# A change to a kernel

A Trainium2 kernel in raw Bass. Each change is traced through the code before it is run; then its result is given, and at the end why.

## The inputs

From the reference program:

~~~python
kernel_name = 'mk_conv_preact_d2_conv_nhwc256_r2_d50e73'
~~~

The reference program's inputs, by name, type and shape:

~~~text
x: float32 [32, 56, 56, 128]
L0_conv_qkv_weight: float32 [384, 128]
L0_conv_qkv_bias: float32 [384]
L0_conv_proj_weight: float32 [128, 128]
L0_conv_proj_bias: float32 [128]
L0_conv_rel_pos_table: float32 [169, 8]
L1_conv_w: float32 [3, 3, 128, 128]
L1_conv_pruning_mask: float32 [1152, 128]
~~~

## The kernel

This version passes the check below. Parts that the changes do not touch are left out, as marked.

~~~python
from contextlib import ExitStack
import concourse.bass as bass
from concourse import mybir
ALU = mybir.AluOpType
ACT = mybir.ActivationFunctionType
AX = mybir.AxisListType
F32 = mybir.dt.float32
F16 = mybir.dt.float16
I32 = mybir.dt.int32
RMAX = bass.bass_isa.ReduceOp.max
IMGS, H, W, C = 32, 56, 56, 128
WIN, SHIFT, HEADS = 7, 3, 8
N = WIN * WIN
HD = C // HEADS
ROWS = H // WIN
NWIN = W // WIN
WP = NWIN // 2
PAIRS = HEADS // 2
UNITS = ROWS * PAIRS
ODD = 64
QP = ODD + N
RT = WIN * W
VW = 2 * HD + 2
TAPS = 9
PLANES, KW = 4, 3
TILE_ROWS = 8
TILES = H // TILE_ROWS
TP = TILE_ROWS * W
TPAIRS = TILE_ROWS // 2
PP = TPAIRS * W
SUB = 4
SP_ = TP // SUB
PAD = W + 2
EPS = 1e-5
TINY = 1e-30
RSQRT_SEED = 0x5F3759DF
NEWTON = 3
WRAP = W - SHIFT
LAG_T, LAG_PV = 2, 3
MID, END = 0, 1
OT_AT, PROJ_AT = 7, 9
XC_AT = {2: (1, 3), 3: (3, 5), 4: (5, 6), 6: (0, 1), 8: (6, 7)}
XB_AT = {3: (1, 3), 4: (3, 6), 6: (0, 1), 12: (6, 7)}
G2_JOBS = ((6, END), (7, MID))
NORM2_AT = 9
VHI_AT, VLO_AT = 10, 12
TIN_JOBS = ((10, END), (12, END), (14, MID), (14, END), (15, MID), (17, MID), (18, END))
G1_JOBS = ((21, MID), (22, END))
NORM1_AT, HI_AT, LO_AT = 23, 24, 26
CONV_AT, CONV_STEPS = 12, 4
TOUT_LAG = 0
PLANE_ORDER = (1, 0, 2, 3)
CONV_PARTS = ((0, 2, 4), (3, 4, 5), (2, 2, 2), (6, 6, 0))
STEADY = 2
def live(i, shift=0):
    return not isinstance(i, int) or 0 <= i + shift < IMGS
def need(eng, sem, value):
    if not isinstance(value, int) or value > 0:
        eng.wait_ge(sem, value)
def misc_jobs(i):
    jobs = []
    for r in range(ROWS):
        for first, kind in ((OT_AT, "ot"), (PROJ_AT, "proj")):
            turn, u = divmod(first + PAIRS * r, UNITS)
            if live(i, -turn):
                jobs.append(((u, END), kind, r))
    for k in range(TILES):
        turn, u = tile_turned(k)
        if live(i, -1 - turn):
            jobs.append(((u, END), "tout", k))
    for shift, kind, places in ((-1, "gn2", G2_JOBS), (1, "tin", TIN_JOBS), (1, "gn1", G1_JOBS)):
        if live(i, shift):
            jobs.extend((place, kind, n) for n, place in enumerate(places))
    return sorted(jobs)
def tile_done(k):
    return divmod(CONV_AT + CONV_STEPS * (k + 1) - 1, UNITS)
def tile_turned(k):
    return divmod(CONV_AT + CONV_STEPS * (k + 1) + TOUT_LAG, UNITS)
def half_done(k):
    return divmod(CONV_AT + CONV_STEPS * (k + 1) - 2, UNITS)
def misc_number(i, kind, index):
    if isinstance(i, int):
        before, order = sum(len(misc_jobs(j)) for j in range(-1, i)), misc_jobs(i)
    else:
        order = misc_jobs(STEADY)
        before = i * len(order) + (sum(len(misc_jobs(j)) for j in range(-1, STEADY)) - STEADY * len(order))
    return before + [job[1:] for job in order].index((kind, index))
def misc_at(i, u, places=(MID, END)):
    return [job[1:] for job in misc_jobs(i if isinstance(i, int) else STEADY) if job[0][0] == u and job[0][1] in places]
def roll_pieces(rows, row0=0):
    cut = min(max(WRAP - row0, 0), rows)
    for a, b in ((0, cut), (cut, rows)):
        for c, d in ((0, WRAP), (WRAP, W)):
            if b > a:
                yield slice(a, b), slice(c, d), (row0 + a + SHIFT) % H, (c + SHIFT) % W
def build_block(nc, x, wqkv, bqkv, wproj, bproj, table, wconv, prune, ident_d, group_d, parity_d, mask_d, out):
    with ExitStack() as ctx:
        def sb(name, shape, dt=F32):
            return ctx.enter_context(nc.sbuf_tensor(name, shape, dt))
        def pb(name, shape):
            return ctx.enter_context(nc.psum_tensor(name, shape, F32))
        def sem(name):
            return ctx.enter_context(nc.semaphore(name))
        scores_ps = pb("scores_ps", [128, 2, 512])
        probsT_ps = pb("probsT_ps", [128, 512])
        attn_ps = pb("attn_ps", [128, 512])
        conv_ps = pb("conv_ps", [128, PLANES, 256])
        qkv_ps = pb("qkv_ps", [128, 512])
        misc_ps = pb("misc_ps", [128, 512])
        ident = sb("ident", [128, 128])
        group = sb("group", [128, 128])
        parity = sb("parity", [128, 2])
        three_halves, zero = sb("three_halves", [128, 1]), sb("zero", [128, 1])
        w_in = sb("w_in", [128, 4, C])
        b_in = sb("b_in", [128, 4])
        wT_hi = sb("wT_hi", [128, 4, C], F16)
        wT_lo = sb("wT_lo", [128, 4, C], F16)
        w_f = sb("w_f", [128, 4, C])
        w_max = sb("w_max", [128, 4])
        w_inv = sb("w_inv", [128, 4])
        bv2 = sb("bv2", [128, 2])
# ... lines 122 to 136 left out
        plane = sb("plane", [128, 2, PLANES, TPAIRS, W])
        plane_hi = sb("plane_hi", [128, PLANES, H // 2, PAD], F16)
        plane_lo = sb("plane_lo", [128, PLANES, H // 2, PAD], F16)
        m_1, m_sum, m_diff = sb("m_1", [128, PP]), sb("m_sum", [128, PP]), sb("m_diff", [128, PP])
        conv_y = sb("conv_y", [128, TPAIRS, 2, W])
        x_out = sb("x_out", [SP_, TILES * SUB, C])
        q = sb("q", [128, 2, NWIN, N])
        k = sb("k", [128, 2, NWIN, 2, N])
        v = sb("v", [128, 2, NWIN, PAIRS, VW])
        s_sb = sb("s_sb", [128, 4, WP, 2, N])
        s_max = sb("s_max", [128, 4, 2 * WP])
        probs = sb("probs", [128, 2, WP, 2, ODD])
        probsT = sb("probsT", [128, 2, NWIN, N])
        recip = sb("recip", [128, 2, 2 * WP, 2])
        o_sb = sb("o_sb", [128, WP, C])
        oT_hi = sb("oT_hi", [128, WIN, W], F16)
        oT_lo = sb("oT_lo", [128, WIN, W], F16)
        class Norm:
# ... lines 155 to 181 left out
        scales_ready, rel_ready = sem("scales_ready"), sem("rel_ready")
        setup_done = sem("setup_done")
        x_loaded = [sem(f"x_loaded{t}") for t in range(TILES)]
        x_stored = [sem(f"x_stored{t}") for t in range(TILES)]
        misc_ready, misc_free = sem("misc_ready"), sem("misc_free")
        qkv_ready, qkv_free = sem("qkv_ready"), sem("qkv_free")
        dve_held, pool_held = sem("dve_held"), sem("pool_held")
# ... lines 189 to 194 left out
        probsT_sb = sem("probsT_sb")
        attn_ready = sem("attn_ready")
        recip_ready = sem("recip_ready")
        attn_norm = sem("attn_norm")
        oT_hi_ready = sem("oT_hi_ready")
        xa_free = sem("xa_free")
        xc_ready = sem("xc_ready")
        tok_hi_ready, tok_lo_ready = sem("tok_hi_ready"), sem("tok_lo_ready")
# ... lines 203 to 210 left out
        out_tiles = out.rearrange("n (t a) w c -> n t (a w) c", t=TILES).rearrange("n t (s p) c -> n t p s c", p=SP_)
        def flat(t):
            return t[:].rearrange("p a b -> p (a b)")
        wc_raw = flat(x_b)[:, 0:TAPS * C].rearrange("p (t c) -> p t c", c=C)
        wc_mask = flat(x_b)[:, TAPS * C:2 * TAPS * C].rearrange("p (t c) -> p t c", c=C)
        wc_k = flat(x_c)[:, 0:TAPS * C].rearrange("p (t c) -> p t c", c=C)
        wc_clip = flat(x_c)[:, TAPS * C:2 * TAPS * C].rearrange("p (t c) -> p t c", c=C)
        wc_u = flat(x_b)[:, 0:PLANES * KW * C].rearrange("p (t c) -> p t c", c=C)
        wc_sum = flat(x_n)[:, 0:C]
        wc_neg = flat(x_n)[:, C:2 * C]
        wc_absmax = flat(x_n)[:, 2 * C:3 * C]
        wc_chmax = flat(x_c)[:, 2 * TAPS * C:(2 * TAPS + 1) * C]
# ... lines 223 to 229 left out
        def over_images(eng, body, after_first=lambda: None):
            for i in range(-1, IMGS + 2):
                body(i)
                if i == -1:
                    after_first()
        @block.sync
        def _(sp):
# ... lines 237 to 258 left out
            def body(i):
                for u in range(UNITS):
                    for kind, t in misc_at(i, u):
                        if kind == "tin" and live(i, 2):
                            sp.wait_ge(misc_ready, misc_number(i, kind, t) + 1)
                            sp.dma_start(x_in[:, t * SUB:(t + 1) * SUB, :], x_tiles[i + 2, t]).then_inc(x_loaded[t], 16)
                        if kind == "tout":
                            img = i - 1 - tile_turned(t)[0]
                            sp.wait_ge(misc_free, misc_number(i, kind, t) + 1)
                            sp.dma_start(out_tiles[img, t], x_out[:, t * SUB:(t + 1) * SUB, :]).then_inc(x_stored[t], 16)
            over_images(sp, body)
            for t in range(TILES):
                sp.wait_ge(x_stored[t], 16 * IMGS)
        @block.gpsimd
        def _(pool):
            for buf in (tok_hi, tok_lo, plane_hi, plane_lo):
                last = nc.gpsimd.memset(buf[:], 0.0)
            last.then_inc(zeroed, 1)
            pool.wait_ge(const_in, 16 * N_CONST)
            for m in range(N):
                last = nc.gpsimd.tensor_copy(rel[0:QP, :, m], rel_rev[0:QP, N - 1 - m, :])
            last.then_inc(rel_ready, 1)
            pool.wait_ge(channel_max, 1)
            nc.gpsimd.partition_all_reduce(wc_chmax, wc_absmax, 128, RMAX).then_inc(setup_pool, 1)
            def newton(gn, img):
                tt = nc.gpsimd.tensor_tensor
                done = [0]
                def then(ins):
                    done[0] += 1
                    ins.then_inc(gn.newton, 1)
                    pool.wait_ge(gn.newton, img * (4 * NEWTON + 1) + done[0])
                pool.wait_ge(gn.ready_steps, (img + 1) * 3)
                for _ in range(NEWTON):
                    then(tt(gn.t[:], gn.y[:], gn.y[:], ALU.mult))
                    then(tt(gn.t[:], gn.t[:], gn.half[:], ALU.mult))
                    then(tt(gn.t[:], gn.t[:], three_halves[:], ALU.add))
                    then(tt(gn.y[:], gn.t[:], gn.y[:], ALU.mult))
                then(tt(gn.shift[:], gn.mean[:], gn.y[:], ALU.mult))
                tt(gn.shift[:], zero[:], gn.shift[:], ALU.subtract).then_inc(gn.ready, 1)
            pool.wait_ge(setup_done, 1)
            def body(i):
                for u in range(UNITS):
                    if live(i):
                        pool.wait_ge(max_ready, i * UNITS + u + 1)
                        s = s_sb[0:QP, u % 4].rearrange("p w h m -> p (w h) m")
                        top = s_max[0:QP, u % 4].unsqueeze(2).to_broadcast((QP, 2 * WP, N))
                        nc.gpsimd.tensor_tensor(s, s, top, ALU.subtract).then_inc(sub_ready, 1)
                    for gn, jobs, shift in ((gn1, G1_JOBS, 1), (gn2, G2_JOBS, -1)):
                        if u == jobs[1][0] + 1 and live(i, shift):
                            newton(gn, i + shift)
                    t, half = divmod(u - NORM2_AT, 2)
                    if 0 <= t < TILES and live(i, -1):
                        number = (i - 1) * TILES + t
                        if half == 0:
                            if t == 0:
                                pool.wait_ge(gn2.ready, i)
                                pool.wait_ge(xc_ready, i * len(XC_AT))
                                need(pool, plane_ready, (i - 1) * TILES * 2)
                                if live(i):
                                    pool.wait_ge(tok_lo_ready, (i + 1) * ROWS)
                                pool.sem_inc(pool_held, 1)
                            y0, y1 = t * TILE_ROWS + (t > 0), min((t + 1) * TILE_ROWS + 1, H)
                            nc.gpsimd.tensor_scalar(x_n[:, 1 + y0:1 + y1, :], x_c[:, y0:y1, :], gn2.y[:], gn2.shift[:],
                                                    ALU.mult, ALU.add).then_inc(gn2.applied, 1)
                            pool.wait_ge(gn2.applied, number + 1)
                            need(pool, plane_lo_ready, ((i - 1) * TILES + max(t - 1, 0)) * 2)
                        rows = x_n[:].rearrange("p (r a) w -> p r a w", a=2)
                        d = [rows[:, t * TPAIRS + j // 2:(t + 1) * TPAIRS + j // 2, j % 2, :] for j in range(4)]
                        sums = ((d[0], d[2], ALU.subtract), (d[1], d[2], ALU.add),
                                (d[2], d[1], ALU.subtract), (d[1], d[3], ALU.subtract))
                        for j in (2 * half, 2 * half + 1):
                            last = nc.gpsimd.tensor_tensor(plane[:, t % 2, j], *sums[j])
                        last.then_inc(plane_ready, 1)
                    row = u - NORM1_AT
                    if 0 <= row < ROWS and live(i, 1):
                        if row == 0:
                            pool.wait_ge(gn1.ready, i + 2)
                            need(pool, plane_ready, i * TILES * 2)
                            pool.sem_inc(pool_held, 1)
                        for rows, cols, y0, x0 in roll_pieces(WIN, row * WIN):
                            n, m = rows.stop - rows.start, cols.stop - cols.start
                            rows = slice(1 + row * WIN + rows.start, 1 + row * WIN + rows.stop)
                            last = nc.gpsimd.tensor_scalar(x_n[:, rows, cols], x_a[:, y0:y0 + n, x0:x0 + m],
                                                           gn1.y[:], gn1.shift[:], ALU.mult, ALU.add)
                        last.then_inc(gn1.applied, 1)
            over_images(pool, body)
        @block.scalar
        def _(act):
            act.wait_ge(scales_ready, 1)
            act.wait_ge(zeroed, 1)
            def exp_unit(i, g, slot):
                act.wait_ge(sub_ready, g + 1)
                need(act, probsT_ready, g - 1)
                nc.scalar.activation(probs[0:QP, slot % 2, :, :, 0:N], s_sb[0:QP, slot % 4], ACT.Exp)\
                    .then_inc(probs_ready, 1)
            def evacuate_probsT(i, g, slot):
                act.wait_ge(probsT_ready, g + 1)
                need(act, attn_ready, g - 1)
                nc.scalar.copy(probsT[:, slot % 2], probsT_ps[:].rearrange("p (w n) -> p w n", n=ODD)[:, :, 0:N])\
                    .then_inc(probsT_sb, 1)
            def misc(i, u, place):
                for kind, t in misc_at(i, u, (place,)):
                    number = misc_number(i, kind, t)
                    if kind == "ot":
                        act.wait_ge(misc_ready, number + 1)
                        nc.scalar.copy(oT_hi[:].rearrange("p r (w c) -> p w r c", c=WIN),
                                       misc_ps[:].rearrange("p (w n) -> p w n", n=ODD)[:, :, 0:N]
                                       .rearrange("p w (r c) -> p w r c", c=WIN)).then_inc(oT_hi_ready, 1)
                    if kind == "tin":
                        act.wait_ge(misc_ready, number + 1)
                        need(act, xa_free, (i + 1) * len(XB_AT) - (t < TILES - 1))
                        need(act, gn1.applied, (i + 1) * ROWS)
                        nc.scalar.copy(flat(x_a)[:, t * TP:(t + 1) * TP].rearrange("c (s p) -> c s p", s=SUB),
                                       misc_ps[:].rearrange("c (s p) -> c s p", s=SUB)[:, :, 0:SP_])\
                            .then_inc(misc_free, 1)
                    if kind == "tout":
                        img = i - 1 - tile_turned(t)[0]
                        act.wait_ge(misc_ready, number + 1)
                        need(act, x_stored[t], 16 * img)
                        nc.scalar.copy(x_out[:, t * SUB:(t + 1) * SUB, :],
                                       misc_ps[0:SP_, :].rearrange("p (s c) -> p s c", s=SUB))\
                            .then_inc(misc_free, 1)
            def body(i):
                for u in range(UNITS):
                    if live(i, 0 if u >= 1 else -1):
                        exp_unit(i, i * UNITS + (u - 1), u - 1)
                    for t in range(TILES):
                        turn, at = half_done(t)
                        if u == at and live(i, -1 - turn):
                            number = (i - 1 - turn) * TILES + t
                            act.wait_ge(conv_half, number + 1)
                            need(act, conv_sums, number * 4)
                            nc.scalar.copy(m_1[:], conv_ps[:, 1, 0:PP]).then_inc(m1_ready, 1)
                    if live(i, 0 if u >= LAG_T else -1):
                        evacuate_probsT(i, i * UNITS + (u - LAG_T), u - LAG_T)
                    misc(i, u, MID)
                    r, j = divmod(u, PAIRS)
                    if live(i, 0 if r < ROWS - 1 else 1):
                        number, slot = (i * ROWS + (r + 1)) * 4 + j, (r + 1) % 2
                        act.wait_ge(qkv_ready, number + 1)
                        tokens = qkv_ps[:, 0:RT].rearrange("p (w n) -> p w n", n=N)
                        if j == 0:
                            last = nc.scalar.activation(q[:, slot], tokens, ACT.Identity, bias=q_bias[:], scale=q_scale[:])
                        elif j == 1:
                            for e in range(2):
                                last = nc.scalar.activation(k[:, slot, :, e, :], tokens, ACT.Identity,
                                                            bias=k_bias[:, e:e + 1], scale=k_scale[:, e:e + 1])
                        else:
                            parts = ([(0, 4, 0, 0), (0, 4, 1, 1)] if j == 2 else
                                     [(0, 4, 4, 0), (0, 3, 5, 1), (3, 1, 0, 1)])
                            vals = qkv_ps[:].rearrange("p (w a e d) -> p w a e d", w=NWIN // 2, e=2, d=HD)
                            for b, n, w0, e in parts:
                                half = slice(ODD * e, ODD * e + ODD)
                                last = nc.scalar.copy(v[half, slot, w0:w0 + n, :, e * HD:(e + 1) * HD],
                                                      vals[half, b:b + n, :, e, :])
                        last.then_inc(qkv_free, 1)
                    misc(i, u, END)
                    row = u - HI_AT
                    if 0 <= row < ROWS and live(i, 1):
                        act.wait_ge(gn1.applied, (i + 1) * ROWS + row + 1)
                        need(act, qkv_ready, (i * ROWS + row + 1) * 4)
                        nc.scalar.copy(
                            tok_hi[:, row * NWIN:(row + 1) * NWIN, 0:N].rearrange("p w (r c) -> p w r c", c=WIN),
                            x_n[:, 1 + row * WIN:1 + (row + 1) * WIN, :].rearrange("p r (w c) -> p w r c", c=WIN))\
                            .then_inc(tok_hi_ready, 1)
                    t, half = divmod(u - VHI_AT, 2)
                    if 0 <= t < TILES and live(i, -1):
                        act.wait_ge(plane_ready, ((i - 1) * TILES + t) * 2 + half + 1)
                        need(act, conv_ready, (i - 2) * TILES + t + 1)
                        two = slice(2 * half, 2 * half + 2)
                        nc.scalar.copy(plane_hi[:, two, t * TPAIRS:(t + 1) * TPAIRS, 1:W + 1], plane[:, t % 2, two])\
                            .then_inc(plane_hi_ready, 1)
                    if u in XB_AT and live(i):
                        t0, t1 = XB_AT[u]
                        copied = [tiles[1] for tiles in XC_AT.values()].index(t1) + 1
                        need(act, xc_ready, (i - 1) * len(XC_AT) + copied)
                        need(act, gn2.stat, i * (ROWS + 1) - (2 if 0 < t0 and t1 < TILES else 0))
                        nc.scalar.activation(flat(x_b)[:, t0 * TP:t1 * TP], flat(x_a)[:, t0 * TP:t1 * TP],
                                             ACT.Identity, bias=out_bias[:]).then_inc(xa_free, 1)
            over_images(act, body)
        @block.vector
        def _(dve):
            done = [0]
            def step(ins):
                done[0] += 1
                ins.then_inc(setup_v, 1)
                dve.wait_ge(setup_v, done[0])
            vec = nc.vector
            step(vec.memset(rel_rev, 0.0))
            dve.sem_inc(rel_zeroed, 1)
            for buf, value in ((v, 0.0), (probs, 0.0), (scores_ps, 0.0), (attn_ps, 1.0)):
                vec.memset(buf[:], value)
            vec.memset(three_halves[:], 1.5)
            vec.memset(zero[:], 0.0)
            step(vec.memset(ones, 1.0))
            for e in range(2):
                step(vec.memset(v[ODD * e:ODD * e + N, :, :, :, 2 * HD + e:2 * HD + e + 1], 1.0))
            dve.wait_ge(const_in, 16 * N_CONST)
            wide = (128, TAPS, C)
            by_tap = "p t c -> p c t"
# ... lines 459 to 480 left out
            dve.sem_inc(proj_scaled, 1)
            dve.wait_ge(setup_pe, 4)
            step(vec.tensor_copy(w_f[:, 3, :], misc_ps[:, 0:C]))
            step(vec.tensor_copy(wT_hi[:], w_f[:]))
            step(vec.tensor_tensor(wT_lo[:], w_f[:], wT_hi[:], ALU.subtract))
            step(vec.tensor_scalar(q_scale[:], w_max[:, 0:1], HD ** -0.5, None, ALU.mult))
            step(vec.tensor_scalar(q_bias[:], b_in[:, 0:1], HD ** -0.5, None, ALU.mult))
            step(vec.tensor_scalar(k_scale[:], parity[:], w_max[:, 1:2], None, ALU.mult))
# ... lines 489 to 539 left out
            def norm_third(gn, img, number, steps):
                dve.wait_ge(misc_ready, number + 1)
                n = [0]
                def then(ins):
                    n[0] += 1
                    ins.then_inc(gn.ready_steps, 1)
                    dve.wait_ge(gn.ready_steps, img * steps + n[0])
                vec.tensor_scalar(gn.ve[:], misc_ps[:, 0:1], EPS, None, ALU.add).then_inc(misc_free, 1)
                dve.wait_ge(misc_free, number + 1)
                then(vec.tensor_scalar(gn.half[:], gn.ve[:], -0.5, None, ALU.mult))
                then(vec.tensor_scalar(gn.t[:].bitcast(I32), gn.ve[:].bitcast(I32), 1, None, ALU.logical_shift_right))
                then(vec.tensor_scalar(gn.y[:].bitcast(I32), gn.t[:].bitcast(I32), -1.0, float(RSQRT_SEED), ALU.mult, ALU.add))
            norm_steps = 3
            def body(i):
                for u in range(UNITS):
                    n, rest = divmod(u - (LAG_PV + 2), 2)
                    if rest == 0 and live(i, 0 if n >= 0 else -1):
                        number, half = i * ROWS * 2 + n, n % 2
                        dve.wait_ge(attn_ready, (number + 1) * 2)
                        outputs = attn_ps[0:QP, 0:WP * 2 * VW].rearrange("p (a v) -> p a v", v=VW)
                        vec.reciprocal(recip[0:QP, half], outputs[:, :, 2 * HD:VW]).then_inc(recip_ready, 1)
                        dve.wait_ge(recip_ready, number + 1)
                        if half == 0 and (not isinstance(number, int) or number > 0):
                            turn = i if u >= 2 else i - 1
                            dve.wait_ge(misc_ready, misc_number(turn, "ot", (n // 2 - 1) % ROWS) + 1)
                        for pair in range(2):
                            at = (half * 2 + pair) * 2 * HD
                            last = vec.tensor_tensor(
                                o_sb[0:QP, :, at:at + 2 * HD].rearrange("p w (e d) -> p w e d", d=HD),
                                outputs.rearrange("p (w a) v -> p w a v", a=2)[:, :, pair, 0:2 * HD]
                                .rearrange("p w (e d) -> p w e d", d=HD),
                                recip[0:QP, half].rearrange("p (w a) e -> p w a e", a=2)[:, :, pair].unsqueeze(3)
                                .to_broadcast((QP, WP, 2, HD)), ALU.mult)
                        last.then_inc(attn_norm, 1)
                    turn, at = divmod(u - 1, UNITS)
                    for kind, t in misc_at(i + turn, at):
                        if kind == "ot":
                            row = (i + turn) * ROWS + (t if at >= OT_AT else t - ROWS)
                            dve.wait_ge(oT_hi_ready, row + 1)
                            vec.tensor_tensor(oT_lo[:].rearrange("p r (w c) -> p w r c", c=WIN),
                                              misc_ps[:].rearrange("p (w n) -> p w n", n=ODD)[:, :, 0:N]
                                              .rearrange("p w (r c) -> p w r c", c=WIN),
                                              oT_hi[:].rearrange("p r (w c) -> p w r c", c=WIN), ALU.subtract)\
                                .then_inc(misc_free, 1)
                    if live(i):
                        g = i * UNITS + u
                        dve.wait_ge(scores_ready, g + 1)
# ... lines 587 to 680 left out
            def channel_scales():
                dve.wait_ge(setup_pe, 5)
                step(vec.tensor_copy(wc_scale[:], conv_ps[:, 0, 0:1]))
            over_images(dve, body, channel_scales)
        @block.tensor
        def _(pe):
# ... lines 687 to 700 left out
            def three(out_ps, pairs_of_parts):
                for n, (w, t) in enumerate(pairs_of_parts):
                    last = mm(out_ps, w, t, start=(n == 0), stop=(n == 2))
                return last
# ... lines 705 to 717 left out
            def turn_probs(i, u):
                g = i * UNITS + u
                pe.wait_ge(probs_ready, g + 1)
                need(pe, probsT_sb, g)
                for w in range(WP):
                    last = nc.tensor.transpose(probsT_ps[:, w * 128:w * 128 + QP],
                                               probs[0:QP, u % 2, w].rearrange("p e m -> p (e m)"), ident[0:QP, 0:QP])
                last.then_inc(probsT_ready, 1)
            def values(i, u):
                g, (r, pair) = i * UNITS + u, divmod(u, PAIRS)
                pe.wait_ge(probsT_sb, g + 1)
                if pair == 0:
                    pe.wait_ge(qkv_free, (i * ROWS + r) * 4 + 4)
                if pair % 2 == 0:
                    need(pe, attn_norm, (i * ROWS + r) * 2 + pair // 2)
                for w in range(NWIN):
                    p0, wp = ODD * (w % 2), w // 2
                    at = (wp * 2 + pair % 2) * VW
                    last = mm(attn_ps[p0:p0 + N, at:at + VW], probsT[:, u % 2, w, :], v[:, r % 2, w, pair, :],
                              start=True, stop=True)
                last.then_inc(attn_ready, 1)
            def qkv(i, u):
                r, j = divmod(u, PAIRS)
                row = (r + 1) % ROWS
                number = (i * ROWS + (r + 1)) * 4 + j
                need(pe, qkv_free, number)
                if j == 0:
                    pe.wait_ge(tok_lo_ready, i * ROWS + (r + 1) + 1)
                wins = slice(row * NWIN, (row + 1) * NWIN)
                if j < 2:
                    hi, lo = tok_hi[:, wins, 0:N], tok_lo[:, wins, 0:N]
                    last = three(qkv_ps[:, 0:RT].rearrange("p (w n) -> p w n", n=N),
                                 ((wT_hi[:, j, :], hi), (wT_hi[:, j, :], lo), (wT_lo[:, j, :], hi)))
                else:
                    runs = [(b * C, slice(0, 128), (j - 2) * 4 + b) for b in range(4)]
                    if j == 3:
                        runs[3:] = [(3 * C, slice(0, ODD), NWIN - 1), (3 * C, slice(ODD, 128), 0)]
                    for col, parts, w in runs:
                        at, width = (row * NWIN + w) * ODD, parts.stop - parts.start
                        hi, lo = (t[:].rearrange("p w n -> p (w n)")[:, at:at + width] for t in (tok_hi, tok_lo))
                        last = three(qkv_ps[parts, col:col + C],
                                     ((hi, wT_hi[:, 2, :]), (lo, wT_hi[:, 2, :]), (hi, wT_lo[:, 2, :])))
                last.then_inc(qkv_ready, 1)
            def misc(i, u, kind, t):
                number = misc_number(i, kind, t)
                need(pe, misc_free, number)
                if kind == "tin":
                    pe.wait_ge(x_loaded[t], (i + 2) * 16)
                    for s in range(SUB):
                        last = nc.tensor.transpose(misc_ps[:, s * 128:s * 128 + SP_], x_in[:, t * SUB + s, :],
                                                   ident[0:SP_, 0:SP_])
                if kind == "tout":
                    img = i - 1 - tile_turned(t)[0]
                    pe.wait_ge(conv_out, img * TILES + t + 1)
                    for s in range(SUB):
                        last = nc.tensor.transpose(misc_ps[0:SP_, s * C:(s + 1) * C], result[:, s * SP_:(s + 1) * SP_], ident[:])
                if kind == "ot":
                    pe.wait_ge(attn_norm, (i * ROWS + (t + 1 if u >= OT_AT else t + 1 - ROWS)) * 2)
                    for w in range(WP):
                        last = nc.tensor.transpose(misc_ps[:, w * 128:w * 128 + QP], o_sb[0:QP, w, :], ident[0:QP, 0:QP])
                if kind == "proj":
                    hi, lo = (o[:].rearrange("p r w -> p (r w)") for o in (oT_hi, oT_lo))
                    last = three(misc_ps[:, 0:RT], ((wT_hi[:, 3, :], hi), (wT_hi[:, 3, :], lo), (wT_lo[:, 3, :], hi)))
                if kind in ("gn1", "gn2"):
                    gn, img = (gn1, i + 1) if kind == "gn1" else (gn2, i - 1)
                    if t == 0:
                        pe.wait_ge(gn.mv_ready, img + 1)
                    else:
                        pe.wait_ge(gn.var_ready, (img + 1) * 3)
                    last = mm(misc_ps[:, 0:2], group[:], gn.mv[:] if t == 0 else gn.var[:], start=True, stop=True)
                last.then_inc(misc_ready, 1)
            def conv(i, u, place):
                turn = 0 if u >= CONV_AT else 1
                k, at = divmod(u + turn * UNITS - CONV_AT, CONV_STEPS)
                img = i - 1 - turn
                if k >= TILES or not live(img):
                    return
                first = sum(map(sum, CONV_PARTS[:at])) + sum(CONV_PARTS[at][:place])
                for n in range(first, first + CONV_PARTS[at][place]):
                    j, (part, dx) = PLANE_ORDER[n // (3 * KW)], divmod(n % (3 * KW), KW)
                    if n == 0:
                        need(pe, conv_sums, (img * TILES + k) * 4)
                    half, rest = divmod(n, 2 * 3 * KW)
                    if rest == 0:
                        pe.wait_ge(plane_hi_ready, (img * TILES + k) * 2 + half + 1)
                    if rest == 2 * KW:
                        pe.wait_ge(plane_lo_ready, (img * TILES + k) * 2 + half + 1)
                    w, p = ((wc_hi, plane_hi), (wc_lo, plane_hi), (wc_hi, plane_lo))[part]
                    last = mm(conv_ps[:, j, 0:PP].rearrange("p (r w) -> p r w", w=W), w[:, j * KW + dx, :],
                              p[:, j, k * TPAIRS:(k + 1) * TPAIRS, dx:dx + W],
                              start=(n % (3 * KW) == 0), stop=(n % (3 * KW) == 3 * KW - 1))
                    if n == 2 * 3 * KW - 1:
                        last.then_inc(conv_half, 1)
                    if n == PLANES * 3 * KW - 1:
                        last.then_inc(conv_ready, 1)
            def body(i):
                for u in range(UNITS):
                    if u % 2 == 0 and live(i):
                        scores(i, u)
                    conv(i, u, 0)
                    if live(i, 0 if u >= LAG_T else -1):
                        turn_probs(i if u >= LAG_T else i - 1, (u - LAG_T) % UNITS)
                    for job in misc_at(i, u, (MID,)):
                        misc(i, u, *job)
                    conv(i, u, 1)
                    late = (u - LAG_PV) % 2 == 0
                    have_values = live(i, 0 if u >= LAG_PV else -1)
                    if have_values and not late:
                        values(i if u >= LAG_PV else i - 1, (u - LAG_PV) % UNITS)
                    if live(i, 0 if u // PAIRS < ROWS - 1 else 1):
                        qkv(i, u)
                    if have_values and late:
                        values(i if u >= LAG_PV else i - 1, (u - LAG_PV) % UNITS)
                    conv(i, u, 2)
                    for job in misc_at(i, u, (END,)):
                        misc(i, u, *job)
            def channel_scales():
                pe.wait_ge(setup_done, 1)
                nc.tensor.transpose(conv_ps[:, 0, 0:C], wc_chmax, ident[:]).then_inc(setup_pe, 1)
            over_images(pe, body, channel_scales)
N_CONST = 12 + 2 * WIN
_INS = ["x", "L0_conv_qkv_weight", "L0_conv_qkv_bias", "L0_conv_proj_weight", "L0_conv_proj_bias",
# ... lines 840 to 843 left out
    ident = np.eye(C, dtype=np.float32)
# ... lines 845 to 852 left out
    for a, row in enumerate((0, ROWS - 1)):
# ... lines 854 to 858 left out
def kernel(**inputs):
# ... lines 860 to 865 left out
    for name, a in [(n, inputs[n]) for n in _INS] + list(_constants().items()):
        a = _np.ascontiguousarray(a)
        arrays[f"in_{name}_dram"] = a
        args.append(nc.dram_tensor(f"in_{name}_dram", a.shape, _mybir.dt.from_np(a.dtype), kind="ExternalInput").ap())
    args.append(nc.dram_tensor("out_0_dram", (IMGS, H, W, C), F32, kind="ExternalOutput").ap())
# ... lines 871 to 874 left out
~~~

## The check

Each version is built for the chip and then run in the instruction-level simulator with its race detector on. The run must end, and the outputs must be finite and agree with the reference within bounds. A version can fail by a data race, a semaphore race, a deadlock, NaN or inf, wrong values, a read of memory that it has not written, or a refusal by the build. The simulator fills memory that was never written with NaN and refuses most reads of bytes that still belong to an earlier tile. The race detector takes semaphore waits and drains, with what follows from them, as order. Queue order serves between TensorE's matmuls and transposes, except in the row-tile case below; on another engine it does not order a compute instruction's write after an earlier compute instruction's read, whatever the distance. It also counts as data races, when nothing orders them, two engines on one PSUM bank and 32-partition quadrant, reads included; two matmuls from different row tiles of one tiling mode into one bank and quadrant; and two Pool instructions in which different Q7 cores both read or both write the same 16 partitions, the cores being counted from each operand's start partition. A wait on an engine's compute instruction covers its earlier compute instructions. Most reads of SBUF or PSUM bytes last written under another tensor's name are refused, padding included.

## Change 1, to the kernel above

~~~diff
--- before.py
+++ after.py
@@ -1,4 +1,5 @@
 from contextlib import ExitStack
+from itertools import product
 import concourse.bass as bass
 from concourse import mybir
 ALU = mybir.AluOpType
@@ -20,7 +21,9 @@
 ODD = 64
 QP = ODD + N
 RT = WIN * W
-VW = 2 * HD + 2
+PT_SLOTS = 6
+VALUES_AT = 6
+OUT_SLOTS = 2
 TAPS = 9
 PLANES, KW = 4, 3
 TILE_ROWS = 8
@@ -36,7 +39,7 @@
 RSQRT_SEED = 0x5F3759DF
 NEWTON = 3
 WRAP = W - SHIFT
-LAG_T, LAG_PV = 2, 3
+LAG_T = 2
 MID, END = 0, 1
 OT_AT, PROJ_AT = 7, 9
 XC_AT = {2: (1, 3), 3: (3, 5), 4: (5, 6), 6: (0, 1), 8: (6, 7)}
@@ -60,7 +63,7 @@
 def misc_jobs(i):
     jobs = []
     for r in range(ROWS):
-        for first, kind in ((OT_AT, "ot"), (PROJ_AT, "proj")):
+        for first, kind in ((OT_AT, "rec"), (PROJ_AT, "proj")):
             turn, u = divmod(first + PAIRS * r, UNITS)
             if live(i, -turn):
                 jobs.append(((u, END), kind, r))
@@ -87,6 +90,13 @@
     return before + [job[1:] for job in order].index((kind, index))
 def misc_at(i, u, places=(MID, END)):
     return [job[1:] for job in misc_jobs(i if isinstance(i, int) else STEADY) if job[0][0] == u and job[0][1] in places]
+def rec_number(row):
+    img, r = divmod(row, ROWS)
+    return misc_number(img + (OT_AT + PAIRS * r) // UNITS, "rec", r)
+def row_of(i, u, first):
+    r, rest = divmod(u - first, PAIRS)
+    turn, r = divmod(r, ROWS)
+    return (i + turn) * ROWS + r if rest == 0 and live(i, turn) else None
 def roll_pieces(rows, row0=0):
     cut = min(max(WRAP - row0, 0), rows)
     for a, b in ((0, cut), (cut, rows)):
@@ -111,11 +121,11 @@
         group = sb("group", [128, 128])
         parity = sb("parity", [128, 2])
         three_halves, zero = sb("three_halves", [128, 1]), sb("zero", [128, 1])
-        w_in = sb("w_in", [128, 4, C])
         b_in = sb("b_in", [128, 4])
         wT_hi = sb("wT_hi", [128, 4, C], F16)
         wT_lo = sb("wT_lo", [128, 4, C], F16)
-        w_f = sb("w_f", [128, 4, C])
+        head_ones = sb("head_ones", [128, NWIN, 2 * HD])
+        head_rows = sb("head_rows", [128, NWIN, C])
         w_max = sb("w_max", [128, 4])
         w_inv = sb("w_inv", [128, 4])
         bv2 = sb("bv2", [128, 2])
@@ -139,16 +149,17 @@
         plane_lo = sb("plane_lo", [128, PLANES, H // 2, PAD], F16)
         m_1, m_sum, m_diff = sb("m_1", [128, PP]), sb("m_sum", [128, PP]), sb("m_diff", [128, PP])
         conv_y = sb("conv_y", [128, TPAIRS, 2, W])
-        x_out = sb("x_out", [SP_, TILES * SUB, C])
+        x_out = sb("x_out", [SP_, OUT_SLOTS * SUB, C])
         q = sb("q", [128, 2, NWIN, N])
         k = sb("k", [128, 2, NWIN, 2, N])
-        v = sb("v", [128, 2, NWIN, PAIRS, VW])
+        v = sb("v", [128, 2, NWIN, PAIRS, 2 * HD])
         s_sb = sb("s_sb", [128, 4, WP, 2, N])
         s_max = sb("s_max", [128, 4, 2 * WP])
         probs = sb("probs", [128, 2, WP, 2, ODD])
-        probsT = sb("probsT", [128, 2, NWIN, N])
-        recip = sb("recip", [128, 2, 2 * WP, 2])
-        o_sb = sb("o_sb", [128, WP, C])
+        probsT = sb("probsT", [128, PT_SLOTS, NWIN, N])
+        recip = sb("recip", [128, N])
+        values_sb = sb("values_sb", [128, NWIN, N])
+        o_sb = sb("o_sb", [128, NWIN, N])
         oT_hi = sb("oT_hi", [128, WIN, W], F16)
         oT_lo = sb("oT_lo", [128, WIN, W], F16)
         class Norm:
@@ -182,7 +193,7 @@
         scales_ready, rel_ready = sem("scales_ready"), sem("rel_ready")
         setup_done = sem("setup_done")
         x_loaded = [sem(f"x_loaded{t}") for t in range(TILES)]
-        x_stored = [sem(f"x_stored{t}") for t in range(TILES)]
+        x_stored = [sem(f"x_stored{slot}") for slot in range(OUT_SLOTS)]
         misc_ready, misc_free = sem("misc_ready"), sem("misc_free")
         qkv_ready, qkv_free = sem("qkv_ready"), sem("qkv_free")
         dve_held, pool_held = sem("dve_held"), sem("pool_held")
@@ -195,8 +206,9 @@
         probsT_sb = sem("probsT_sb")
         attn_ready = sem("attn_ready")
         recip_ready = sem("recip_ready")
-        attn_norm = sem("attn_norm")
-        oT_hi_ready = sem("oT_hi_ready")
+        values_copied = sem("values_copied")
+        oT_hi_ready, oT_lo_ready = sem("oT_hi_ready"), sem("oT_lo_ready")
+        head_consts = sem("head_consts")
         xa_free = sem("xa_free")
         xc_ready = sem("xc_ready")
         tok_hi_ready, tok_lo_ready = sem("tok_hi_ready"), sem("tok_lo_ready")
@@ -216,6 +228,8 @@
         wc_k = flat(x_c)[:, 0:TAPS * C].rearrange("p (t c) -> p t c", c=C)
         wc_clip = flat(x_c)[:, TAPS * C:2 * TAPS * C].rearrange("p (t c) -> p t c", c=C)
         wc_u = flat(x_b)[:, 0:PLANES * KW * C].rearrange("p (t c) -> p t c", c=C)
+        early = plane[:].rearrange("p s j r w -> p (s j r w)")
+        w_in, w_f = (early[:, j * 4 * C:(j + 1) * 4 * C].rearrange("p (t c) -> p t c", c=C) for j in range(2))
         wc_sum = flat(x_n)[:, 0:C]
         wc_neg = flat(x_n)[:, C:2 * C]
         wc_absmax = flat(x_n)[:, 2 * C:3 * C]
@@ -265,10 +279,12 @@
                         if kind == "tout":
                             img = i - 1 - tile_turned(t)[0]
                             sp.wait_ge(misc_free, misc_number(i, kind, t) + 1)
-                            sp.dma_start(out_tiles[img, t], x_out[:, t * SUB:(t + 1) * SUB, :]).then_inc(x_stored[t], 16)
+                            slot = (img * TILES + t) % OUT_SLOTS
+                            sp.dma_start(out_tiles[img, t], x_out[:, slot * SUB:(slot + 1) * SUB, :])\
+                                .then_inc(x_stored[slot], 16)
             over_images(sp, body)
-            for t in range(TILES):
-                sp.wait_ge(x_stored[t], 16 * IMGS)
+            for slot in range(OUT_SLOTS):
+                sp.wait_ge(x_stored[slot], 16 * (IMGS * TILES // OUT_SLOTS))
         @block.gpsimd
         def _(pool):
             for buf in (tok_hi, tok_lo, plane_hi, plane_lo):
@@ -278,6 +294,19 @@
             for m in range(N):
                 last = nc.gpsimd.tensor_copy(rel[0:QP, :, m], rel_rev[0:QP, N - 1 - m, :])
             last.then_inc(rel_ready, 1)
+            nc.gpsimd.memset(head_ones[:], 0.0).then_inc(head_consts, 1)
+            pool.wait_ge(head_consts, 1)
+            for e in range(2):
+                for a in range(2):
+                    diagonal = flat(head_ones)[ODD * e:ODD * e + ODD, a * HD + e::2 * HD + 2]
+                    nc.gpsimd.memset(diagonal, 1.0).then_inc(head_consts, 1)
+                    pool.wait_ge(head_consts, 2 + 2 * e + a)
+            rows = ident[:].rearrange("k (p x) -> k p x", x=2 * HD)
+            for w in range(NWIN):
+                last = nc.gpsimd.tensor_copy(
+                    head_rows[:, w, :].rearrange("k (p e d) -> k p e d", e=2, d=HD),
+                    rows[:, :, 2 * w:2 * w + 2].unsqueeze(3).to_broadcast((128, PAIRS, 2, HD)))
+            last.then_inc(head_consts, 1)
             pool.wait_ge(channel_max, 1)
             nc.gpsimd.partition_all_reduce(wc_chmax, wc_absmax, 128, RMAX).then_inc(setup_pool, 1)
             def newton(gn, img):
@@ -353,17 +382,13 @@
                     .then_inc(probs_ready, 1)
             def evacuate_probsT(i, g, slot):
                 act.wait_ge(probsT_ready, g + 1)
-                need(act, attn_ready, g - 1)
-                nc.scalar.copy(probsT[:, slot % 2], probsT_ps[:].rearrange("p (w n) -> p w n", n=ODD)[:, :, 0:N])\
+                if g >= PT_SLOTS:
+                    act.wait_ge(attn_ready, (g - PT_SLOTS) // PAIRS + 1)
+                nc.scalar.copy(probsT[:, g % PT_SLOTS], probsT_ps[:].rearrange("p (w n) -> p w n", n=ODD)[:, :, 0:N])\
                     .then_inc(probsT_sb, 1)
             def misc(i, u, place):
                 for kind, t in misc_at(i, u, (place,)):
                     number = misc_number(i, kind, t)
-                    if kind == "ot":
-                        act.wait_ge(misc_ready, number + 1)
-                        nc.scalar.copy(oT_hi[:].rearrange("p r (w c) -> p w r c", c=WIN),
-                                       misc_ps[:].rearrange("p (w n) -> p w n", n=ODD)[:, :, 0:N]
-                                       .rearrange("p w (r c) -> p w r c", c=WIN)).then_inc(oT_hi_ready, 1)
                     if kind == "tin":
                         act.wait_ge(misc_ready, number + 1)
                         need(act, xa_free, (i + 1) * len(XB_AT) - (t < TILES - 1))
@@ -374,8 +399,9 @@
                     if kind == "tout":
                         img = i - 1 - tile_turned(t)[0]
                         act.wait_ge(misc_ready, number + 1)
-                        need(act, x_stored[t], 16 * img)
-                        nc.scalar.copy(x_out[:, t * SUB:(t + 1) * SUB, :],
+                        turn, slot = divmod(img * TILES + t, OUT_SLOTS)
+                        need(act, x_stored[slot], 16 * turn)
+                        nc.scalar.copy(x_out[:, slot * SUB:(slot + 1) * SUB, :],
                                        misc_ps[0:SP_, :].rearrange("p (s c) -> p s c", s=SUB))\
                             .then_inc(misc_free, 1)
             def body(i):
@@ -391,7 +417,19 @@
                             nc.scalar.copy(m_1[:], conv_ps[:, 1, 0:PP]).then_inc(m1_ready, 1)
                     if live(i, 0 if u >= LAG_T else -1):
                         evacuate_probsT(i, i * UNITS + (u - LAG_T), u - LAG_T)
+                    row = row_of(i, u, VALUES_AT + 2)
+                    if row is not None:
+                        act.wait_ge(misc_free, rec_number(row) + 1)
+                        nc.scalar.copy(oT_hi[:].rearrange("p r (w c) -> p w r c", c=WIN),
+                                       o_sb[:].rearrange("p w (r c) -> p w r c", c=WIN)).then_inc(oT_hi_ready, 1)
                     misc(i, u, MID)
+                    row = row_of(i, u, VALUES_AT)
+                    if row is not None:
+                        act.wait_ge(attn_ready, row + 1)
+                        if row > 0:
+                            act.wait_ge(misc_free, rec_number(row - 1) + 1)
+                        nc.scalar.copy(values_sb[:], attn_ps[:, 0:RT].rearrange("p (w n) -> p w n", n=N))\
+                            .then_inc(values_copied, 1)
                     r, j = divmod(u, PAIRS)
                     if live(i, 0 if r < ROWS - 1 else 1):
                         number, slot = (i * ROWS + (r + 1)) * 4 + j, (r + 1) % 2
@@ -446,13 +484,11 @@
             vec = nc.vector
             step(vec.memset(rel_rev, 0.0))
             dve.sem_inc(rel_zeroed, 1)
-            for buf, value in ((v, 0.0), (probs, 0.0), (scores_ps, 0.0), (attn_ps, 1.0)):
+            for buf, value in ((v, 0.0), (probs, 0.0), (scores_ps, 0.0)):
                 vec.memset(buf[:], value)
             vec.memset(three_halves[:], 1.5)
             vec.memset(zero[:], 0.0)
             step(vec.memset(ones, 1.0))
-            for e in range(2):
-                step(vec.memset(v[ODD * e:ODD * e + N, :, :, :, 2 * HD + e:2 * HD + e + 1], 1.0))
             dve.wait_ge(const_in, 16 * N_CONST)
             wide = (128, TAPS, C)
             by_tap = "p t c -> p c t"
@@ -481,8 +517,8 @@
             dve.sem_inc(proj_scaled, 1)
             dve.wait_ge(setup_pe, 4)
             step(vec.tensor_copy(w_f[:, 3, :], misc_ps[:, 0:C]))
-            step(vec.tensor_copy(wT_hi[:], w_f[:]))
-            step(vec.tensor_tensor(wT_lo[:], w_f[:], wT_hi[:], ALU.subtract))
+            step(vec.tensor_copy(wT_hi[:], w_f))
+            step(vec.tensor_tensor(wT_lo[:], w_f, wT_hi[:], ALU.subtract))
             step(vec.tensor_scalar(q_scale[:], w_max[:, 0:1], HD ** -0.5, None, ALU.mult))
             step(vec.tensor_scalar(q_bias[:], b_in[:, 0:1], HD ** -0.5, None, ALU.mult))
             step(vec.tensor_scalar(k_scale[:], parity[:], w_max[:, 1:2], None, ALU.mult))
@@ -552,35 +588,25 @@
             norm_steps = 3
             def body(i):
                 for u in range(UNITS):
-                    n, rest = divmod(u - (LAG_PV + 2), 2)
-                    if rest == 0 and live(i, 0 if n >= 0 else -1):
-                        number, half = i * ROWS * 2 + n, n % 2
-                        dve.wait_ge(attn_ready, (number + 1) * 2)
-                        outputs = attn_ps[0:QP, 0:WP * 2 * VW].rearrange("p (a v) -> p a v", v=VW)
-                        vec.reciprocal(recip[0:QP, half], outputs[:, :, 2 * HD:VW]).then_inc(recip_ready, 1)
-                        dve.wait_ge(recip_ready, number + 1)
-                        if half == 0 and (not isinstance(number, int) or number > 0):
-                            turn = i if u >= 2 else i - 1
-                            dve.wait_ge(misc_ready, misc_number(turn, "ot", (n // 2 - 1) % ROWS) + 1)
-                        for pair in range(2):
-                            at = (half * 2 + pair) * 2 * HD
-                            last = vec.tensor_tensor(
-                                o_sb[0:QP, :, at:at + 2 * HD].rearrange("p w (e d) -> p w e d", d=HD),
-                                outputs.rearrange("p (w a) v -> p w a v", a=2)[:, :, pair, 0:2 * HD]
-                                .rearrange("p w (e d) -> p w e d", d=HD),
-                                recip[0:QP, half].rearrange("p (w a) e -> p w a e", a=2)[:, :, pair].unsqueeze(3)
-                                .to_broadcast((QP, WP, 2, HD)), ALU.mult)
-                        last.then_inc(attn_norm, 1)
+                    row = row_of(i, u, VALUES_AT + 1)
+                    if row is not None:
+                        dve.wait_ge(attn_ready, row + 1)
+                        vec.reciprocal(recip[:], attn_ps[:, RT:RT + N]).then_inc(recip_ready, 1)
+                    row = row_of(i, u, VALUES_AT + 3)
+                    if row is not None:
+                        dve.wait_ge(oT_hi_ready, row + 1)
+                        vec.tensor_tensor(oT_lo[:].rearrange("p r (w c) -> p w r c", c=WIN),
+                                          o_sb[:].rearrange("p w (r c) -> p w r c", c=WIN),
+                                          oT_hi[:].rearrange("p r (w c) -> p w r c", c=WIN), ALU.subtract)\
+                            .then_inc(oT_lo_ready, 1)
                     turn, at = divmod(u - 1, UNITS)
                     for kind, t in misc_at(i + turn, at):
-                        if kind == "ot":
+                        if kind == "rec":
                             row = (i + turn) * ROWS + (t if at >= OT_AT else t - ROWS)
-                            dve.wait_ge(oT_hi_ready, row + 1)
-                            vec.tensor_tensor(oT_lo[:].rearrange("p r (w c) -> p w r c", c=WIN),
-                                              misc_ps[:].rearrange("p (w n) -> p w n", n=ODD)[:, :, 0:N]
-                                              .rearrange("p w (r c) -> p w r c", c=WIN),
-                                              oT_hi[:].rearrange("p r (w c) -> p w r c", c=WIN), ALU.subtract)\
-                                .then_inc(misc_free, 1)
+                            dve.wait_ge(values_copied, row + 1)
+                            dve.wait_ge(misc_ready, misc_number(i + turn, kind, t) + 1)
+                            vec.tensor_tensor(o_sb[:], misc_ps[:, 0:RT].rearrange("p (w n) -> p w n", n=N),
+                                              values_sb[:], ALU.mult).then_inc(misc_free, 1)
                     if live(i):
                         g = i * UNITS + u
                         dve.wait_ge(scores_ready, g + 1)
@@ -723,18 +749,22 @@
                     last = nc.tensor.transpose(probsT_ps[:, w * 128:w * 128 + QP],
                                                probs[0:QP, u % 2, w].rearrange("p e m -> p (e m)"), ident[0:QP, 0:QP])
                 last.then_inc(probsT_ready, 1)
-            def values(i, u):
-                g, (r, pair) = i * UNITS + u, divmod(u, PAIRS)
-                pe.wait_ge(probsT_sb, g + 1)
-                if pair == 0:
-                    pe.wait_ge(qkv_free, (i * ROWS + r) * 4 + 4)
-                if pair % 2 == 0:
-                    need(pe, attn_norm, (i * ROWS + r) * 2 + pair // 2)
-                for w in range(NWIN):
-                    p0, wp = ODD * (w % 2), w // 2
-                    at = (wp * 2 + pair % 2) * VW
-                    last = mm(attn_ps[p0:p0 + N, at:at + VW], probsT[:, u % 2, w, :], v[:, r % 2, w, pair, :],
-                              start=True, stop=True)
+            def values(row):
+                if row == 0:
+                    pe.wait_ge(head_consts, 6)
+                pe.wait_ge(probsT_sb, (row + 1) * PAIRS)
+                pe.wait_ge(qkv_free, (row + 1) * 4)
+                need(pe, values_copied, row)
+                need(pe, recip_ready, row)
+                for w, pair in product(range(NWIN), range(PAIRS)):
+                    parts = slice(2 * HD * pair, 2 * HD * (pair + 1))
+                    mm(attn_ps[parts, w * N:(w + 1) * N], v[:, row % 2, w, pair, :],
+                       probsT[:, (row * PAIRS + pair) % PT_SLOTS, w, :], start=True, stop=True)
+                for w, pair in product(range(NWIN), range(PAIRS)):
+                    parts = slice(2 * HD * pair, 2 * HD * (pair + 1))
+                    last = mm(attn_ps[parts, RT:RT + N], head_ones[:, w, :],
+                              probsT[:, (row * PAIRS + pair) % PT_SLOTS, w, :],
+                              start=(w == 0), stop=(w == NWIN - 1))
                 last.then_inc(attn_ready, 1)
             def qkv(i, u):
                 r, j = divmod(u, PAIRS)
@@ -771,11 +801,12 @@
                     pe.wait_ge(conv_out, img * TILES + t + 1)
                     for s in range(SUB):
                         last = nc.tensor.transpose(misc_ps[0:SP_, s * C:(s + 1) * C], result[:, s * SP_:(s + 1) * SP_], ident[:])
-                if kind == "ot":
-                    pe.wait_ge(attn_norm, (i * ROWS + (t + 1 if u >= OT_AT else t + 1 - ROWS)) * 2)
-                    for w in range(WP):
-                        last = nc.tensor.transpose(misc_ps[:, w * 128:w * 128 + QP], o_sb[0:QP, w, :], ident[0:QP, 0:QP])
+                if kind == "rec":
+                    pe.wait_ge(recip_ready, i * ROWS + (t + 1 if u >= OT_AT else t + 1 - ROWS))
+                    for w in range(NWIN):
+                        last = mm(misc_ps[:, w * N:(w + 1) * N], head_rows[:, w, :], recip[:], start=True, stop=True)
                 if kind == "proj":
+                    pe.wait_ge(oT_lo_ready, i * ROWS + (t + 1 if u >= PROJ_AT else t + 1 - ROWS))
                     hi, lo = (o[:].rearrange("p r w -> p (r w)") for o in (oT_hi, oT_lo))
                     last = three(misc_ps[:, 0:RT], ((wT_hi[:, 3, :], hi), (wT_hi[:, 3, :], lo), (wT_lo[:, 3, :], hi)))
                 if kind in ("gn1", "gn2"):
@@ -820,14 +851,11 @@
                     for job in misc_at(i, u, (MID,)):
                         misc(i, u, *job)
                     conv(i, u, 1)
-                    late = (u - LAG_PV) % 2 == 0
-                    have_values = live(i, 0 if u >= LAG_PV else -1)
-                    if have_values and not late:
-                        values(i if u >= LAG_PV else i - 1, (u - LAG_PV) % UNITS)
+                    row = row_of(i, u, VALUES_AT)
+                    if row is not None:
+                        values(row)
                     if live(i, 0 if u // PAIRS < ROWS - 1 else 1):
                         qkv(i, u)
-                    if have_values and late:
-                        values(i if u >= LAG_PV else i - 1, (u - LAG_PV) % UNITS)
                     conv(i, u, 2)
                     for job in misc_at(i, u, (END,)):
                         misc(i, u, *job)
~~~

### Trace

1. Hunks in order.
- Import `product`; `VW` goes; `PT_SLOTS = 6`, `VALUES_AT = 6`, `OUT_SLOTS = 2`; `LAG_PV` goes.
- `misc_jobs`: "ot" becomes "rec" at the same units; helpers `rec_number`, `row_of`.
- SBUF: `w_in`, `w_f` become views of `plane`; new `head_ones`, `head_rows`, `values_sb`; `x_out` two slots, `probsT` six slots, `v`, `recip`, `o_sb` reshaped.
- Semaphores: `x_stored` per slot; `attn_norm` goes; `values_copied`, `oT_lo_ready`, `head_consts` come.
- SP: stores from `x_out` slots.
- Pool: builds `head_ones`, `head_rows`.
- ScalarE: new `probsT` wait, `oT_hi` from `o_sb`, `values_sb` from `attn_ps`, `x_out` slots.
- VectorE: memsets of `attn_ps` and of the ones columns go; reciprocal from `attn_ps`; `oT_lo`; `o_sb` product.
- TensorE: `values(row)` per row, "rec" matmuls, "proj" wait.

2. Constants. C = 128, HD = 16, N = 49, ROWS = 8, NWIN = 8, PAIRS = 4, UNITS = 32, RT = 392, TILES = 7. `row_of(0, u, 6)` gives row 0 at u = 6, row 1 at 10, row 6 at 30; for i = 1, u = 2: divmod(-4, 4) = (-1, 0), divmod(-1, 8) = (-1, 7), row 7. The offsets +1, +2, +3 give u = 7, 8, 9 for row 0.

3. Pool setup. `head_ones` is 8 × 32 = 256 columns. The step is 34; starts 0, 1, 16, 17 give eight columns each, the largest 17 + 238 = 255. Column 34w + start is window w, local column 2w + 16a + e, at most 31. The count runs 1, then waits 2, 3, 4, 5 (`2 + 2 * e + a`), then 6 after the copies, matching `pe.wait_ge(head_consts, 6)`. Each memset is followed by its wait. Do different cores touch the same 16 partitions in two unordered instructions? The e = 1 memsets start at partition 64, but each is waited on before the next. The `head_rows` copies read `ident` and write from partition 0, the same cores in all eight. `ident` is loaded before `pool.wait_ge(const_in, 16 * N_CONST)`, assuming it counts in that semaphore; the load is left out.

4. Denominator values. The ones cover all 64 partitions of each half, including key slots 49 to 63. Those rows of `probsT` come from `probs` columns 49 to 63, zeroed by the kept `(probs, 0.0)` memset and never written by exp (`0:N`). The sum is unaffected. In partition 32·pair + m, the sum over w holds head e of window w at m = 2w + e and 2w + 16 + e, so all 128 rows are positive and the reciprocal is finite. `head_rows[k, w, (p e d)]` is 1 at k = 32p + 2w + e, which picks the matching row for output channel (p, e, d). The layout agrees with `values_sb`.

5. PSUM flags in `values`. `attn_ps` is one bank, 441 of 512 columns used. Each pair writes its own quadrant (32 partitions from 0, 32, 64, 96). The value matmuls all start and stop, and all come before the sums. The four sum groups are interleaved, but the Trainium skill, PSUM — Partial Sum Buffer, states that a first matmul clears bits only in the quadrants it writes and that groups in different quadrants of a bank are independent. All operands span 128 rows, so no row tiles arise. Accumulation holds.

6. `probsT` slots. Unit g is evacuated at u = g + 2. Row 0 needs `probsT_sb` ≥ 4, produced at u = 5, before `values` at u = 6. Unit 6 reuses slot 0 at u = 8 and waits `attn_ready` ≥ 1; unit 10 reuses slot 4 (row 1) and waits (10 − 6)//4 + 1 = 2, row 1's increment. Last: g = 1023 waits 255, produced earlier than row 255's `values`. The overwrite follows the readers.

7. Who reads `attn_ps` after `values(row)`? Two engines do.
ScalarE at u = 6:
`act.wait_ge(attn_ready, row + 1)`, for row > 0 `act.wait_ge(misc_free, rec_number(row - 1) + 1)`, then `nc.scalar.copy(values_sb[:], attn_ps[:, 0:RT]...)`.
VectorE at u = 7:
`dve.wait_ge(attn_ready, row + 1)`, then `vec.reciprocal(recip[:], attn_ps[:, RT:RT + N])`.
Both cover all 128 partitions of the same bank, at disjoint columns. Does anything order them? VectorE waits on `values_copied` only at u = 8, in the "rec" product, after the reciprocal. ScalarE never waits on `recip_ready`, and its `misc_free` wait concerns the previous row.

8. Could an indirect chain cover it? VectorE would need, before the head of its u = 7, a wait on something following ScalarE's copy at u = 6. In ScalarE's u = 6 the later increments are `qkv_free`, `xa_free` (XB_AT[6]) and, for some u, `misc_free`, `tok_hi_ready`, `plane_hi_ready`. TensorE's `qkv` at u = 6 waits `qkv_free` ≥ 6, the evacuation from ScalarE's u = 5; the u = 6 evacuation is first awaited in TensorE's u = 7, after that unit's earlier jobs. VectorE at u = 6 waits `scores_ready` ≥ 7, from TensorE work issued at the head of u = 6, before `values`. For i = 0, u = 6 has no misc job, since gn2 needs image −1. The rest of the VectorE body is left out and is not guessed at; the diff adds no `values_copied` wait there. On the printed lines the two reads are unordered from row 0 on. The Trainium skill, PSUM — Partial Sum Buffer, states that a ScalarE read with a VectorE read on one bank and quadrant collides even at disjoint columns, and the check counts it as a data race.

9. `recip` overwrite. The reciprocal of row 1 (u = 11) follows VectorE's u = 8 wait `misc_ready` ≥ rec job of row 0, so TensorE's read has ended. TensorE's rewrite of `attn_ps` waits `values_copied` and `recip_ready` ≥ row, covering both readers.

10. `o_sb` and `oT`. The product of row 1 (u = 12) overwrites `o_sb`, read by ScalarE (covered by `oT_hi_ready` ≥ 1 at u = 9) and by VectorE's `oT_lo`. That increment is awaited by "proj" of row 0 at u = 9, which precedes "rec" of row 1 on TensorE, and `misc_ready` carries it back. `oT_hi` of row 1 waits `misc_free` for rec 1, downstream of the same chain, so "proj" 0 is complete. The product has one PSUM input only.

11. `x_out`. Tile numbers 0 to 223 alternate slots; number 2 waits `x_stored0` ≥ 16, number 223 waits 16 × 111; the final wait is 16 × 112 per slot. One store per slot is in flight.

12. `w_in`, `w_f` take 1024 of the 2·4·4·56 = 1792 columns of `plane`, under that name. Pool first writes `plane` after `pool.wait_ge(setup_done, 1)`. Their other uses are left out. Space shrinks: `x_out` drops 10 KiB and the weights 4 KiB, against about 13 KiB added.

13. Weighing. Shapes, counts and PSUM flags close, and no deadlock appears. The one fault found is the unordered pair of reads of `attn_ps` in steps 7 and 8, met at row 0 of image 0 and independent of timing, since the detector goes by waits. A build refusal in the new Pool patterns or an unseen ordering remains possible but has no printed support. The forecast is a data race, a PSUM bank conflict.

Verdict before the run: it fails with a data race (chance of passing: 7 in 100).

### Result

The version failed with a data race.

~~~text
PsumBankConflict: PSUM bank conflict (core 0): Activation READ(attn_ps) and the earlier DVE READ(attn_ps) both use PSUM bank 3, partitions 0-31, and nothing orders them: the earlier instruction is DVE instruction #100 and engine Activation is only synchronized with DVE instructions through #97.
Prior Instruction I-22669 : DVE Reciprocal wait:S[attn_ready]>=1 out=[dt.float32@recip_set:[[49, 128], [1, 49]]] in=[dt.float32@attn_ps_set+392:[[512, 128], [1, 49]]]  update:S[recip_ready]++1
Current Instruction I-7373 : ACT TensorCopy wait:S[attn_ready]>=1 out=[dt.float32@values_sb_set:[[392, 128], [1, 392]]] in=[dt.float32@attn_ps_set:[[512, 128], [1, 392]]]  update:S[values_copied]++1
~~~

## Trying a fix

Steps 7 and 8 found this fault: the Activation copy into `values_sb` and the DVE Reciprocal read `attn_ps`, bank 3, both waiting only `attn_ready` >= 1; Activation is synchronized through DVE #97, not #100. The repair makes VectorE wait on `values_copied`, since its reciprocal comes one unit later.

~~~diff
--- before.py
+++ after.py
@@ -591,5 +591,5 @@
                     row = row_of(i, u, VALUES_AT + 1)
                     if row is not None:
-                        dve.wait_ge(attn_ready, row + 1)
+                        dve.wait_ge(values_copied, row + 1)
                         vec.reciprocal(recip[:], attn_ps[:, RT:RT + N]).then_inc(recip_ready, 1)
                     row = row_of(i, u, VALUES_AT + 3)
~~~

`values_copied` reaches row + 1 only after the ScalarE copy, which itself waited `attn_ready`, so the reciprocal follows both the matmuls and that read. The copy needs `misc_free` only from the previous row's product, four units earlier, so no cycle appears. `values(row)` still waits for both readers. The main risk is a second fault in left-out lines that this early stop hid, such as an order once given by the removed `attn_ready` waits. Chance of passing: 85 in 100.

The patched version passed the check.

The patched version passed, which confirms that the two reads were the only fault that the check met; it was not run on a chip. The patch cures the fault and gives up the overlap of copy and reciprocal, which the bank forbids. A wait on `recip_ready` before ScalarE's copy would order the two reads as well, but it was not run, and whether it can deadlock rests on left-out VectorE lines. The forecast's "four units earlier" is false: row 0's product stands at u = 8, row 1's copy at u = 10, two units later.

## Why change 1 failed

The rule is the check's: accesses of two engines to one bank and quadrant race when nothing orders them, reads included. The Trainium skill, PSUM — Partial Sum Buffer, agrees, and adds that colliding readers mostly get wrong data, so a chip would be harmed whenever the two reads overlap in time. Before the change the reciprocal and the products on `attn_ps` all ran on VectorE, so there was no second reader engine.

The trace in hindsight. Steps 7 and 8 decided it. One slip is in step 8: "waits `qkv_free` ≥ 6". At i = 0, u = 6 the job number is (0·8 + 2)·4 + 2 = 10, so `qkv` waits `qkv_free` ≥ 10; the evacuation it names, from ScalarE's u = 5, is the right one, so the argument stands. Step 8 rested on the left-out VectorE lines holding no covering wait; the message confirms it. Steps 3 and 12 rested on the left-out `ident` load and uses of `w_in`, `w_f`; the patched version keeps them and the Pool patterns, settling those doubts for the simulator only.

To carry over. When a change lets two engines use one PSUM bank and quadrant, check that a wait, direct or through a chain, orders the two accesses themselves, also when both are reads. A shared wait on the producer does not, and disjoint columns of one bank and quadrant still collide.
